# A change to a kernel

A Trainium2 kernel in raw Bass. Each change is traced through the code before it is run; then its result is given, and at the end why.

## The inputs

From the reference program:

~~~python
kernel_name = 'mk_prb_d1_jaxref_r4_80b870'
_drawn_inputs = setup_inputs
def setup_inputs(seed: int=0):
    np.random.seed(seed)
    _w = jnp.asarray
    def _L0_attn_setup():
        import jax, jax.numpy as jnp
        import numpy as np
        HEADS = 32
        key = jax.random.key(seed)
        ks = jax.random.split(key, 5)
        H = 1024
        B, S = (2, 512)
        w_scale = 1.0 / np.sqrt(H)
        return {'x': jax.random.normal(ks[0], (B, S, H), dtype=jnp.float32), 'attn_qkvw': jax.random.normal(ks[1], (H, 3 * H), dtype=jnp.float32) * w_scale, 'attn_qkvb': jax.random.normal(ks[2], (3 * H,), dtype=jnp.float32) * 0.02, 'attn_ow': jax.random.normal(ks[3], (H, H), dtype=jnp.float32) * w_scale, 'attn_ob': jax.random.normal(ks[4], (H,), dtype=jnp.float32) * 0.02}
    _L0_attn_in = _L0_attn_setup()
    def _L0_ffn_setup():
        import jax, jax.numpy as jnp
        import numpy as np
        IN_F = 1024
        OUT_F = 1024
        RANK = 8
        NUM_EXPERTS = 64
        TOP_K = 16
        ROUTER_DIM = 16
        ALPHA = 32
        SCALING = ALPHA / TOP_K
        BOTTLENECK = NUM_EXPERTS * RANK
        key = jax.random.key(seed)
        ks = jax.random.split(key, 5)
        x = jax.random.normal(ks[0], (4, 1024, IN_F), dtype=jnp.float32)
        bound_a = float(np.sqrt(6.0 / IN_F))
        A_w = jax.random.uniform(ks[1], (BOTTLENECK, IN_F), jnp.float32, -bound_a, bound_a)
        B_w = jax.random.normal(ks[2], (OUT_F, BOTTLENECK), dtype=jnp.float32) * 0.02
        Wq_w = jax.random.normal(ks[3], (ROUTER_DIM, IN_F), dtype=jnp.float32) * 0.02
        keys = jax.random.normal(ks[4], (NUM_EXPERTS, ROUTER_DIM), dtype=jnp.float32) * 0.01
        return {'x': x, 'A_w': A_w, 'B_w': B_w, 'Wq_w': Wq_w, 'keys': keys}
    _L0_ffn_in = _L0_ffn_setup()
    _d = {'L0_attn_x': _L0_attn_in['x'], 'L0_attn_attn_qkvw': _L0_attn_in['attn_qkvw'], 'L0_attn_attn_qkvb': _L0_attn_in['attn_qkvb'], 'L0_attn_attn_ow': _L0_attn_in['attn_ow'], 'L0_attn_attn_ob': _L0_attn_in['attn_ob'], 'L0_ffn_A_w': _L0_ffn_in['A_w'], 'L0_ffn_B_w': _L0_ffn_in['B_w'], 'L0_ffn_Wq_w': _L0_ffn_in['Wq_w'], 'L0_ffn_keys': _L0_ffn_in['keys']}
    _x0 = _d['L0_attn_x']
    _d['L0_attn_x'] = jax.random.normal(jax.random.fold_in(jax.random.key(seed), 1), (1, 2048, 1024), dtype=_x0.dtype)
    del _x0
    return _d
def setup_inputs(seed=0):
    import zlib
    import numpy as np
    out = dict(_drawn_inputs(seed))
    spreads = {}
    factors = {'L0_attn_attn_qkvb': 2.833, 'L0_attn_attn_ob': 2.885}
    for name, (base, spread) in spreads.items():
        noise = np.random.default_rng([zlib.crc32(name.encode()), seed]).standard_normal(out[name].shape)
        drawn = base * np.exp(spread * noise) if base else spread * noise
        out[name] = jnp.asarray(drawn.astype(out[name].dtype))
    for name, factor in factors.items():
        out[name] = (out[name] * factor).astype(out[name].dtype)
    return out
~~~

## The kernel

This version passes the check below. Parts that the changes do not touch are left out, as marked.

~~~python
from contextlib import ExitStack
import concourse.bass as bass
from concourse import mybir
F32 = mybir.dt.float32
F32R = mybir.dt.float32r
ALU = mybir.AluOpType
ACT = mybir.ActivationFunctionType
AX_X = mybir.AxisListType.X
P = 128
T = 2048
D = 1024
HEADS = 32
HD = D // HEADS
SCALE = HD ** -0.5
EPS = 1e-5
KT = D // P
TT = T // P
NQ = 512
QB = T // NQ
CHUNK = NQ // P
EXPERTS = 64
RANK = 8
BOTTLENECK = EXPERTS * RANK
ROUTER = 16
SCALING = 2.0
LOWEST = -3.0e38
ROUTER_BLOCK = 0
QK_BLOCKS = 2 * D // P
V_BLOCKS = D // P
Z_BLOCKS = BOTTLENECK // P
V0 = 1 + QK_BLOCKS
Z0 = V0 + V_BLOCKS
# ... lines 33 to 45 stand in the diff
    if isinstance(value, int) and value <= 0:
        return
    eng.wait_ge(sem, value)
def project_inputs(nc, x, wcat, keys_t, qk_scr, v_scr, gate_scr, cz_scr):
    with ExitStack() as ctx:
        def sb(name, shape, dt=F32):
            return ctx.enter_context(nc.sbuf_tensor(name, shape, dt))
        def sem(name):
            return ctx.enter_context(nc.semaphore(name))
        xhi = sb("xhi", [P, KT, T], F32R)
        xlo = sb("xlo", [P, KT, T], F32R)
        wraw = sb("wraw", [P, 2, WROW])
        whi = sb("whi", [P, 2, KT * P], F32R)
        wlo = sb("wlo", [P, 2, KT * P], F32R)
        ehi = sb("ehi", [P, 2, T])
        elo = sb("elo", [P, 2, T])
        stage = sb("stage", [P, 2 * T])
        ident = sb("ident", [P, P])
# ... lines 64 to 67 left out
        top = sb("top", [P, TT, 16])
        gsum = sb("gsum", [P, TT, 2])
        ps = ctx.enter_context(nc.psum_tensor("ps_a", [P, 8, NQ], F32))
        ps_flat = ps[:, :, :].rearrange("p b n -> p (b n)")
# ... lines 72 to 74 left out
        sc_flat = stage[:, T:T + TT * EXPERTS]
        sc = sc_flat.rearrange("p (t e) -> p t e", e=EXPERTS)
        left_flat = stage[:, T + TT * EXPERTS:T + 2 * TT * EXPERTS]
        left = left_flat.rearrange("p (t e) -> p t e", e=EXPERTS)
        gate_t = stage[0:EXPERTS, 0:T]
# ... lines 80 to 112 left out
        def product(blk, nb):
            return 2 * nb + blk + 1 if isinstance(blk, int) and blk < 2 else quarter(blk, nb)
        def hi_count(blk, nb):
            return 4 * blk + nb - 3
        def transposed(t):
            u = t % 2
            return ps[:, 4 + 2 * u:6 + 2 * u, :].rearrange("p b (k n) -> p (b k) n", n=P)
# ... lines 120 to 123 left out
        def _(sp):
            def load_w(blk, slot):
                sp.dma_start(wraw[:, slot, :], wcat[bass.ds(blk, 1), :, :].rearrange("a p n -> (a p) n")) \
                    .then_inc(w_loaded[slot], 16)
# ... lines 128 to 131 left out
            def store_qk(blk, u):
                row = (blk - 1) * P
                for part, ev in ((0, ehi), (1, elo)):
                    sp.dma_start(qk_scr[part, bass.ds(row, P), :], ev[:, u, :]).then_inc(stored[u], 16)
# ... lines 136 to 140 left out
            with sp.Fori(1, QB) as c:
                for t in range(CHUNK):
                    sp.wait_ge(xn_ready, CHUNK * c + t - CHUNK + 1)
                    sp.dma_start(x_in[:, t, :], x[bass.ds((CHUNK * c + t) * P, P), :]).then_inc(x_loaded[t], 16)
# ... lines 145 to 168 left out
            for b in range(Z_BLOCKS):
                blk, u = Z0 + b, b % 2
                sp.wait_ge(lo_done, quarter(blk, 3))
                for half in range(2):
                    c = slice(half * T // 2, (half + 1) * T // 2)
                    sp.dma_start(cz_scr[D + b * P:D + (b + 1) * P, c], elo[:, u, c]).then_inc(stored[u], 16)
# ... lines 175 to 180 left out
        def _(pool):
            pool.memset(ident[:, :], 0.0).then_inc(ident_done, 1)
# ... lines 183 to 194 left out
        def _(pe):
            pe.wait_ge(ident_done, 2)
            def transpose_x(c, half):
                for t in (2 * half, 2 * half + 1):
                    n = CHUNK * c + t
                    pe.wait_ge(xn_ready, n + 1)
                    wait(pe, xlo_done, n - 1)
                    for k in range(KT):
                        last = pe.transpose(ps[:, 4 + 2 * (t % 2) + k // 4, (k % 4) * P:(k % 4 + 1) * P],
                                            xn[:, t, k * P:(k + 1) * P], ident[:, :])
                    last.then_inc(xt_ready, 1)
            def project(slot, nb):
                n = 0
                tk = bass.ds(nb * NQ, NQ)
                for k in range(KT):
                    wk = slice(k * P, (k + 1) * P)
                    for w, xx in ((whi, xhi), (whi, xlo), (wlo, xhi)):
                        last = pe.matmul(ps_flat[:, tk], w[:, slot, wk], xx[:, k, tk],
                                         start=(n == 0), stop=(n == 3 * KT - 1))
                        n += 1
                last.then_inc(mm_ready, 1)
            def qk_block(u, blk):
                pe.wait_ge(wlo_done, blk + 1)
                for nb in range(QB):
                    wait(pe, lo_done, quarter(blk - 1, nb))
# ... lines 220 to 238 left out
            for t in range(TT):
                last = pe.matmul(ps[:, 6 + t // 8, (t % 8) * EXPERTS:(t % 8 + 1) * EXPERTS],
                                 qr_t[:, t * P:(t + 1) * P], keys[:, :], start=True, stop=True)
            last.then_inc(score_ready, 1)
            qk_block(1, 2)
            pe.wait_ge(gate_ready, 1)
            for t in range(TT):
                last = pe.transpose(ps[0:EXPERTS, 4 + t // 4, (t % 4) * P:(t % 4 + 1) * P], sc[:, t, :], ident[:, :])
            last.then_inc(gtr_ready, 1)
# ... lines 248 to 251 left out
            def transpose_v(u, blk, nb):
                pe.wait_ge(hi_done, hi_count(blk, nb))
                pe.wait_ge(lo_done, quarter(blk, nb) - 2)
                for t in range(4):
                    c = slice(nb * NQ + t * P, nb * NQ + (t + 1) * P)
                    last = pe.transpose(ps[:, 4 + nb % 2, t * P:(t + 1) * P], ehi[:, u, c], ident[:, :])
                last.then_inc(vtr_ready, 1)
# ... lines 259 to 271 left out
        def _(act):
            def round_w(blk, slot, loads):
                act.wait_ge(w_loaded[slot], 16 * loads)
                wait(act, mm_ready, product(blk - 2, 3) if not isinstance(blk, int) or blk >= 2 else 0)
                act.activation(whi[:, slot, :], wraw[:, slot, 0:KT * P], ACT.Copy).then_inc(whi_done, 1)
# ... lines 277 to 302 left out
            def part(i, rounded):
# ... lines 304 to 324 left out
        def _(dve):
            def normalise(c, half):
                for t in (2 * half, 2 * half + 1):
                    n = CHUNK * c + t
                    dve.wait_ge(x_loaded[t], 16 * (c + 1))
                    for part in range(2):
                        dve.bn_stats(stats[:, t, part, :], x_in[:, t, part * 512:(part + 1) * 512]) \
                            .then_inc(stats_done, 1)
                    dve.wait_ge(stats_done, 2 * n + 2)
                    dve.sem_inc(stats_seen, 1)
                    dve.bn_aggr(mv[:, t, :], stats[:, t, :, :]).then_inc(mean_done, 1)
                    dve.wait_ge(mean_done, n + 1)
                    dve.tensor_scalar(mv[:, t, 1:2], mv[:, t, 1:2], EPS, None, ALU.add).then_inc(var_ready, 1)
                for t in (2 * half, 2 * half + 1):
                    n = CHUNK * c + t
                    dve.wait_ge(std_ready, n + 1)
                    dve.reciprocal(std[:, t, 1:2], std[:, t, 0:1]).then_inc(rstd_done, 1)
                    dve.wait_ge(rstd_done, n + 1)
                    wait(dve, xt_ready, n - CHUNK + 1)
                    dve.tensor_scalar(xn[:, t, :], x_in[:, t, :], mv[:, t, 0:1], std[:, t, 1:2],
                                      ALU.subtract, ALU.mult).then_inc(xn_ready, 1)
# ... lines 346 to 359 left out
            with dve.Fori(1, QB) as c:
                normalise(c, 0)
                rest_x(c - 1, 1)
                normalise(c, 1)
                rest_x(c, 0)
                router_query(c - 1)
            rest_x(QB - 1, 1)
            router_query(QB - 1)
            def rest(u, blk):
                for nb in range(QB):
                    c = slice(nb * NQ, (nb + 1) * NQ)
                    dve.wait_ge(hi_done, hi_count(blk, nb))
                    dve.scalar_tensor_tensor(out=elo[:, u, c].bitcast(F32R), in0=ps[:, nb, :],
                                             scalar=wraw[:, (u + 1) % 2, KT * P:WROW], in1=ehi[:, u, c],
                                             op0=ALU.add, op1=ALU.subtract).then_inc(lo_done, 1)
# ... lines 375 to 379 left out
            def before():
                dve.wait_ge(top_step, steps[0])
            dve.wait_ge(score_ready, 1)
            done(dve.tensor_copy(sc_flat, ps[:, 6:8, :].rearrange("p b n -> p (b n)")))
            before()
            for t in range(TT):
                done(dve.max(top[:, t, 0:8], sc[:, t, :]))
            before()
            for t in range(TT):
                done(dve.match_replace(left[:, t, :], top[:, t, 0:8], sc[:, t, :], LOWEST))
            before()
            for t in range(TT):
                done(dve.max(top[:, t, 8:16], left[:, t, :]))
            before()
            for t in range(TT):
                done(dve.match_replace(left[:, t, :], top[:, t, 8:16], left[:, t, :], LOWEST))
            before()
            done(dve.tensor_tensor(left_flat, left_flat, sc_flat, ALU.not_equal))
            before()
            dve.tensor_tensor(sc, sc, top[:, :, 0:1].broadcast_to([P, TT, EXPERTS]), ALU.subtract) \
                .then_inc(shifted_ready, 1)
            dve.wait_ge(gexp_ready, 1)
            done(dve.tensor_tensor(sc_flat, sc_flat, left_flat, ALU.mult))
            before()
            done(dve.tensor_reduce(gsum[:, :, 0:1], sc, AX_X, ALU.add))
            before()
            done(dve.reciprocal(gsum[:, :, 1:2], gsum[:, :, 0:1]))
            before()
            done(dve.tensor_scalar(gsum[:, :, 0:1], gsum[:, :, 1:2], SCALING, None, ALU.mult))
            before()
            dve.tensor_tensor(sc, sc, gsum[:, :, 0:1].broadcast_to([P, TT, EXPERTS]), ALU.mult) \
# ... lines 411 to 413 left out
            dve.tensor_copy(gate_t, ps[0:EXPERTS, 4:8, :].rearrange("p b n -> p (b n)")).then_inc(gate_t_ready, 1)
            with dve.Fori(1, QK_BLOCKS // 2) as i:
# ... lines 416 to 418 left out
            with dve.Fori(QK_BLOCKS // 2, (QK_BLOCKS + V_BLOCKS) // 2) as i:
                for u, blk in pair(i):
                    dve.wait_ge(stored[u], 32 * i)
                    for nb in range(QB):
                        dve.wait_ge(vtr_ready, quarter(blk - V0, nb))
                        dve.tensor_copy(elo[:, u, nb * NQ:(nb + 1) * NQ], ps[:, 4 + nb % 2, :]).then_inc(lo_done, 1)
            for b in range(Z_BLOCKS):
                blk, u = Z0 + b, b % 2
                dve.wait_ge(stored[u], 32 * ((blk - 1) // 2))
                dve.wait_ge(gates_loaded[u], 16 * RANK * (b // 2 + 1))
                for nb in range(QB):
                    c = slice(nb * NQ, (nb + 1) * NQ)
                    dve.wait_ge(mm_ready, quarter(blk, nb))
                    dve.tensor_tensor(elo[:, u, c], ps[:, nb, :], gates[:, u, c], ALU.mult).then_inc(lo_done, 1)
def attend(nc, qk_scr, v_scr, recip_scr, cz_scr, w2, w_early, early_loaded):
    with ExitStack() as ctx:
        def sb(name, shape, dt=F32):
            return ctx.enter_context(nc.sbuf_tensor(name, shape, dt))
        def sem(name):
            return ctx.enter_context(nc.semaphore(name))
        kp = [sb(f"kp{s}", [P, T], F32R) for s in range(SLOTS)]
        qp = [sb(f"qp{s}", [P, T], F32R) for s in range(SLOTS)]
# ... lines 441 to 446 stand in the diff
        sums_q = sb("sums_q", [P, T // P])
        recip_q = sb("recip_q", [P, T // P])
# ... lines 449 to 460 stand in the diff
        v_loaded = [sem(f"v_loaded{s}") for s in range(SLOTS)]
        negmax_loaded = [sem(f"negmax_loaded{s}") for s in range(SLOTS)]
        st_ready = sem("st_ready")
# ... lines 464 to 472 stand in the diff
        sums_spread = sem("sums_spread")
        recip_done = sem("recip_done")
        recip_stored = sem("recip_stored")
# ... lines 476 to 535 stand in the diff
                        .then_inc(sums_spread, 16)
                sp.wait_ge(recip_done, h + 1)
                sp.dma_start(recip_scr.rearrange("(p c) -> p c", p=P), recip_q[:, :]).then_inc(recip_stored, 16)
                sp.wait_ge(recip_stored, 16 * (h + 1))
# ... lines 540 to 567 stand in the diff
        def _(pool):
            pool.memset(ident[:, :], 0.0).then_inc(ident_done, 1)
            pool.wait_ge(ident_done, 1)
            pool.affine_select(out=ident[:, :], in_=ident[:, :], compare_op=ALU.not_equal, fill=1.0,
                               base=0, pattern=[[-1, P]], channel_multiplier=1).then_inc(ident_done, 1)
            pool.memset(ones[:, :], 1.0).then_inc(ones_done, 1)
            for s in range(SLOTS):
# ... lines 575 to 768 stand in the diff
            return ctx.enter_context(nc.sbuf_tensor(name, shape, dt))
        def sem(name):
            return ctx.enter_context(nc.semaphore(name))
        whi = sb("w2hi", [P, OUT_KT, D], F32R)
        wlo = sb("w2lo", [P, OUT_KT, D], F32R)
        w_late = sb("w2_late", [P, OUT_KT - EARLY, D])
        craw = sb("craw", [P, 2, OUT_KT, P])
        chi = sb("chi", [P, 2, OUT_KT, P], F32R)
        clo = sb("clo", [P, 2, OUT_KT, P], F32R)
        xt = sb("xt", [P, 2, D])
        ob = sb("ob", [P, D])
        res = sb("res", [P, 2, D])
        ps = ctx.enter_context(nc.psum_tensor("ps_c", [P, 8, NQ], F32))
        w_loaded = [sem(f"w2_loaded{k}") for k in range(EARLY, OUT_KT)]
# ... lines 783 to 798 left out
        def _(sp):
            def load(i, u):
                tok = bass.ds((2 * i + u) * P, P)
                sp.dma_start(craw[:, u, :, :], cz_scr[:, tok].rearrange("(k p) t -> p k t", p=P)) \
                    .then_inc(c_loaded[u], 16)
                sp.dma_start(xt[:, u, :], x[tok, :]).then_inc(x_loaded[u], 16)
            load(0, 0)
# ... lines 806 to 808 left out
            load(0, 1)
            with sp.Fori(0, TT // 2 - 1) as i:
                for u in range(2):
# ... lines 812 to 814 left out
                    load(i + 1, u)
                    sp.dma_start(out[bass.ds((2 * i + u) * P, P), :], res[:, u, :]).then_inc(out_stored[u], 16)
            for u in range(2):
                n = TT - 1 + u
                sp.wait_ge(res_ready, n)
                sp.dma_start(out[(n - 1) * P:n * P, :], res[:, u, :]).then_inc(out_stored[u], 16)
            for u in range(2):
                sp.wait_ge(out_stored[u], 16 * TT // 2)
        @block.gpsimd
        def _(pool):
            pool.wait_ge(ob_loaded, 16)
            with pool.Fori(0, TT // 2) as i:
                for u in range(2):
                    pool.wait_ge(x_loaded[u], 16 * (i + 1))
                    pool.tensor_tensor(xt[:, u, :], xt[:, u, :], ob[:, :], ALU.add).then_inc(xb_done, 1)
        @block.tensor
        def _(pe):
            def tile(i, u, first=False):
                pe.wait_ge(chi_done, 2 * i + u + 1)
                pe.wait_ge(clo_done, 2 * i + u + 1)
                wait(pe, res_ready, 2 * i + u - 1)
                n = 0
                for k in range(OUT_KT):
                    if first:
                        pe.wait_ge(whi_done, k + 1)
                        pe.wait_ge(wlo_done, k + 1)
                    for c, w in ((chi, whi), (chi, wlo), (clo, whi)):
                        for b in range(2):
                            last = pe.matmul(ps[:, 2 * u + b, :], c[:, u, k, :], w[:, k, b * NQ:(b + 1) * NQ],
                                             start=(n == 0), stop=(n == 3 * OUT_KT - 1))
                        n += 1
                last.then_inc(mm_ready, 1)
            tile(0, 0, True)
            tile(0, 1)
            with pe.Fori(1, TT // 2) as i:
# ... lines 850 to 852 left out
        def _(act):
            def split(i, u):
                act.wait_ge(c_loaded[u], 16 * (i + 1))
                wait(act, mm_ready, 2 * i + u - 1)
                act.activation(chi[:, u, :, :], craw[:, u, :, :], ACT.Copy).then_inc(chi_done, 1)
            def split_w(k):
                act.wait_ge(early_loaded if k < EARLY else w_loaded[k - EARLY], 16)
                act.activation(whi[:, k, :], raw_w(k), ACT.Copy).then_inc(whi_done, 1)
# ... lines 861 to 870 left out
        def _(dve):
# ... lines 872 to 879 left out
            def finish(i, u):
                dve.wait_ge(mm_ready, 2 * i + u + 1)
                dve.wait_ge(xb_done, 2 * i + u + 1)
                wait(dve, out_stored[u], 16 * i)
                dve.tensor_tensor(res[:, u, :], ps[:, 2 * u:2 * u + 2, :].rearrange("p b n -> p (b n)"),
                                  xt[:, u, :], ALU.add).then_inc(res_ready, 1)
# ... lines 886 to 900 left out
def build(nc, x, wcat, keys_t, w2, bias, out):
    qk_scr = nc.dram_tensor("qk_scr", [2, 2 * D, T], F32, kind="Internal").ap()
    v_scr = nc.dram_tensor("v_scr", [V_BLOCKS, P, T], F32, kind="Internal").ap()
    gate_scr = nc.dram_tensor("gate_scr", [EXPERTS, T], F32, kind="Internal").ap()
    recip_scr = nc.dram_tensor("recip_scr", [T], F32, kind="Internal").ap()
    cz_scr = nc.dram_tensor("cz_scr", [D + BOTTLENECK, T], F32, kind="Internal").ap()
# ... lines 907 to 938 left out
~~~

## The check

Each version is built for the chip and then run in the instruction-level simulator with its race detector on. The run must end, and the outputs must be finite and agree with the reference within bounds. A version can fail by a data race, a semaphore race, a deadlock, NaN or inf, wrong values, a read of memory that it has not written, or a refusal by the build. The simulator fills memory that was never written with NaN and refuses most reads of bytes that still belong to an earlier tile.

## Change 1, to the kernel above

~~~diff
--- before.py
+++ after.py
@@ -33,13 +33,17 @@
 BLOCKS = Z0 + Z_BLOCKS
 WROW = KT * P + 1
 PACK = 3 * HD
-POOL_TILES = [0, 1, 2, 3, 4, 6, 7, 8, 9, 11, 12, 14]
+BASE_TILE = 0
+CHAIN_TILES = [2, 5, 8, 11, 14]
+POOL_TILES = [1, 3, 4, 6, 7, 9, 10, 12, 13, 15]
 LAST_POOL_TILES = [0, 1, 2, 3, 4, 6, 8, 10]
-POOL_OPS = len(POOL_TILES) - 1
-LEAD = 3
-POOL_SUMS_AT, TAKE_SUMS_AT, RECIPROCAL_AT, NORMALISE_AT = 3, 4, 8, 10
+LAST_ONES_TILES = [5, 7, 9, 11, 12, 13, 14, 15]
+LAST = HEADS - 1
+SLOTS = 3
 RING = 8
-SLOTS = 4
+LEAD = 4
+TRANSPOSED_AT = TT - LEAD + 1
+SUMS_AT, TAKE_SUMS_AT, RECIPROCAL_AT, NORMALISE_AT = 4, 5, 9, 10
 OUT_KT = KT + Z_BLOCKS
 EARLY = 6
 def wait(eng, sem, value):
@@ -441,6 +445,7 @@
         vh = [sb(f"vh{s}", [P, TT, HD]) for s in range(SLOTS)]
         probs = [sb(f"probs{s}", [P, T]) for s in range(RING)]
         psum_p = [sb(f"psum_p{s}", [P, T]) for s in range(2)]
+        psum_q = [sb(f"psum_q{s}", [P, T]) for s in range(2)]
         raw_ctx = [sb(f"raw_ctx{s}", [P, NQ]) for s in range(2)]
         out_ctx = [sb(f"out_ctx{s}", [P, NQ]) for s in range(2)]
         sums_b = sb("sums_b", [P, NQ])
@@ -449,12 +454,12 @@
         recip_b = sb("recip_b", [P, NQ])
         part_max = [sb(f"part_max{s}", [P, TT, QB]) for s in range(2)]
         row_max = [sb(f"row_max{s}", [P, TT]) for s in range(2)]
-        neg_max = [sb(f"neg_max{s}", [TT, P]) for s in range(SLOTS)]
+        neg_max = [sb(f"neg_max{s}", [TT, P]) for s in range(2)]
         ones = sb("ones", [P, HD])
         ident = sb("ident_b", [P, P])
         ps = ctx.enter_context(nc.psum_tensor("ps_b", [P, 8, NQ], F32))
-        ST_BANKS, MAX_BANKS = 2, 4
-        MAX_BANK, PV_BANK, SUM_BANK = 2, 6, 7
+        ST_BANKS, RING_BANKS = 3, 4
+        RING_BANK, PV_BANK = 3, 7
         ident_done = sem("b_ident_done")
         ones_done = sem("ones_done")
         kq_loaded = [sem(f"kq_loaded{s}") for s in range(SLOTS)]
@@ -464,9 +469,12 @@
         exp_done = sem("exp_done")
         pv_done = sem("pv_done")
         pool_done = sem("pool_done")
+        cleared = sem("cleared")
+        chained = sem("chained")
         mx_ready = sem("mx_ready")
         mx_free = sem("mx_free")
         rowmax_ready = sem("rowmax_ready")
+        neg_ready = sem("neg_ready")
         raw_done = sem("raw_done")
         sum_ready = sem("sum_ready")
         sums_taken = sem("sums_taken")
@@ -476,60 +484,82 @@
         recip_loaded = sem("recip_loaded")
         ctx_ready = sem("ctx_ready")
         ctx_stored = [sem("ctx_stored0"), sem("ctx_stored1")]
-        TRANSPOSED_AT = TT - LEAD
-        UNITS = QB * TT + 1
-        LAST = (HEADS // SLOTS - 1, SLOTS - 1)
-        def head(g, j, ahead=0):
-            return g + (j + ahead) // SLOTS, (j + ahead) % SLOTS
-        def number(g, j):
-            return SLOTS * g + j
-        def is_last(g, j):
-            return isinstance(g, int) and (g, j) == LAST
-        def st_bank(g, j, b):
-            return b % (QB if is_last(g, j) else ST_BANKS)
-        def target(g, j, t):
-            return (*head(g, j, 1 if t + LEAD < TT else 2), (t + LEAD) % TT)
-        def has_maxima(g, j, t):
-            return not isinstance(g, int) or number(*target(g, j, t)[:2]) < HEADS
-        def unit(g, j, t, b):
-            r = QB * (TT + LEAD) + 1 + QB * t + b + (1 if t > TRANSPOSED_AT else 0)
-            return SLOTS * UNITS * g + UNITS * j + r, (UNITS * j + r) % MAX_BANKS
-        def transposed_unit(g, j):
-            return unit(g, j, TRANSPOSED_AT, QB if has_maxima(g, j, TRANSPOSED_AT) else 0)
-        def tiles(g, j):
-            by_pool = LAST_POOL_TILES if is_last(g, j) else POOL_TILES
-            return by_pool, [t for t in range(TT) if t not in by_pool]
-        def pool_count(g, j, t):
-            return POOL_OPS * number(g, j) + max(1, tiles(g, j)[0].index(t))
-        def scheduled(engine, body):
-            body(-1, SLOTS - 1, False, False)
-            for j in range(SLOTS):
-                body(0, j, True, j > 0)
-            with engine.Fori(1, LAST[0]) as g:
-                for j in range(SLOTS):
-                    body(g, j, True, True)
-            for j in range(SLOTS):
-                body(LAST[0], j, True, True)
+        def target(h, t):
+            return (h + 1, t + LEAD) if t + LEAD < TT else (h + 2, t + LEAD - TT)
+        def has_maxima(h, t):
+            return target(h, t)[0] < HEADS
+        def first_step(h):
+            return 0 if h >= 0 else -LEAD
+        ring_order = []
+        for h in range(-1, HEADS):
+            for t in range(first_step(h), TT):
+                if has_maxima(h, t):
+                    ring_order += [("max", h, t, b) for b in range(QB)]
+                if t == SUMS_AT and h >= 1:
+                    ring_order.append(("sum", h - 1, 0, 0))
+                if t == TRANSPOSED_AT and h < LAST:
+                    ring_order.append(("flip", h + 1, 0, 0))
+        ring_order.append(("sum", LAST, 0, 0))
+        ring_place = {u: n for n, u in enumerate(ring_order)}
+        maxima_until = [0]
+        for u in ring_order:
+            maxima_until.append(maxima_until[-1] + (u[0] == "max"))
+        def ring_bank(u):
+            return RING_BANK + ring_place[u] % RING_BANKS
+        def maxima_count(u):
+            return maxima_until[ring_place[u] + 1]
+        def wait_ring(eng, u):
+            n = ring_place[u] - RING_BANKS
+            if n < 0:
+                return
+            kind, h = ring_order[n][:2]
+            if kind == "max":
+                eng.wait_ge(mx_free, maxima_until[n + 1])
+            elif kind == "sum":
+                eng.wait_ge(sums_taken, h + 1)
+            else:
+                eng.wait_ge(neg_ready, h + 1)
+        def pool_tiles(h):
+            return LAST_POOL_TILES if h == LAST else POOL_TILES
+        def pool_adds(h):
+            return (len(POOL_TILES) - 1) * h
+        def pool_count(h, t):
+            return pool_adds(h) + max(1, pool_tiles(h).index(t))
+        def chain_count(h, t):
+            return 16 * (len(CHAIN_TILES) * h + CHAIN_TILES.index(t) + 1)
+        def based(h, t):
+            return h < LAST and t == BASE_TILE
+        def slot(h, t):
+            return ((TT - 1) * h + t - (1 if h < LAST else 0)) % RING
+        def tile(h, t):
+            return psum_q[h % 2] if based(h, t) else probs[slot(h, t)]
+        previous = {}
+        held = {}
+        for h in range(HEADS):
+            for t in range(TT):
+                if not based(h, t):
+                    previous[h, t] = held.get(slot(h, t))
+                    held[slot(h, t)] = (h, t)
         block = ctx.enter_context(nc.Block())
         @block.sync
         def _(sp):
-            def load(g, j):
-                h = number(g, j)
+            def load(h):
+                s = h % SLOTS
                 q_row, k_row = h * HD, h * HD + D
                 for r, hl in enumerate((0, 1, 0)):
-                    sp.dma_start(kp[j][r * HD:(r + 1) * HD, :].bitcast(F32), qk_scr[hl, bass.ds(k_row, HD), :]) \
-                        .then_inc(kq_loaded[j], 16)
+                    sp.dma_start(kp[s][r * HD:(r + 1) * HD, :].bitcast(F32), qk_scr[hl, k_row:k_row + HD, :]) \
+                        .then_inc(kq_loaded[s], 16)
                 for r, hl in enumerate((0, 0, 1)):
-                    sp.dma_start(qp[j][r * HD:(r + 1) * HD, :].bitcast(F32), qk_scr[hl, bass.ds(q_row, HD), :]) \
-                        .then_inc(kq_loaded[j], 16)
-                src = v_scr[bass.ds(g, 1), :, :].rearrange("a p (t c) -> (a p) t c", c=P)[:, :, j * HD:(j + 1) * HD]
-                sp.dma_start(vh[j][:, :, :], src).then_inc(v_loaded[j], 16)
-            def load_negmax(g, j):
-                n, _ = transposed_unit(*head(g, j, -1))
-                sp.wait_ge(mx_free, n + 1)
-                sp.dma_start(qp[j][PACK:PACK + 1, :].bitcast(F32), neg_max[j][:, :]).then_inc(negmax_loaded[j], 16)
-            def invert_sums(g, j):
-                h = number(g, j)
+                    sp.dma_start(qp[s][r * HD:(r + 1) * HD, :].bitcast(F32), qk_scr[hl, q_row:q_row + HD, :]) \
+                        .then_inc(kq_loaded[s], 16)
+                c = h % 4 * HD
+                sp.dma_start(vh[s][:, :, :], v_scr[h // 4].rearrange("p (t c) -> p t c", c=P)[:, :, c:c + HD]) \
+                    .then_inc(v_loaded[s], 16)
+            def load_negmax(h):
+                s = h % SLOTS
+                sp.wait_ge(neg_ready, h + 1)
+                sp.dma_start(qp[s][PACK:PACK + 1, :].bitcast(F32), neg_max[h % 2][:, :]).then_inc(negmax_loaded[s], 16)
+            def invert_sums(h):
                 sp.wait_ge(sums_taken, h + 1)
                 for b in range(QB):
                     sp.dma_start(sums_q[b * HD:(b + 1) * HD, :], sums_b[b * HD:b * HD + 1, :]) \
@@ -540,28 +570,26 @@
                 for b in range(QB):
                     sp.dma_start(recip_b[b * HD:(b + 1) * HD, :],
                                  recip_scr[b * NQ:(b + 1) * NQ].partition_broadcast(HD)).then_inc(recip_loaded, 16)
-            def store_ctx(g, j):
-                h = number(g, j)
-                sp.wait_ge(ctx_ready, h + 1)
+            def store_ctx(h):
                 for b in range(QB):
-                    sp.dma_start(cz_scr[bass.ds(h * HD, HD), b * NQ:(b + 1) * NQ],
-                                 out_ctx[j % 2][b * HD:(b + 1) * HD, :]).then_inc(ctx_stored[j % 2], 16)
-            for j in range(SLOTS):
-                load(0, j)
+                    sp.wait_ge(ctx_ready, QB * (h + 1))
+                    sp.dma_start(cz_scr[h * HD:(h + 1) * HD, b * NQ:(b + 1) * NQ],
+                                 out_ctx[h % 2][b * HD:(b + 1) * HD, :]).then_inc(ctx_stored[h % 2], 16)
+            for h in range(SLOTS):
+                load(h)
             sp.dma_start(w_early[:, :, :], w2[0:EARLY * P, :].rearrange("(k p) n -> p k n", p=P)) \
                 .then_inc(early_loaded, 16)
-            def period(g, j, attends, before):
-                gb, jb = head(g, j, -1)
-                if before:
-                    sp.wait_ge(pv_done, 16 * number(g, j))
-                    if not isinstance(gb, int) or gb < LAST[0]:
-                        load(gb + 1, jb)
-                    invert_sums(gb, jb)
-                    store_ctx(gb, jb)
-                if not is_last(g, j):
-                    load_negmax(*head(g, j, 1))
-            scheduled(sp, period)
-            store_ctx(*LAST)
+            load_negmax(0)
+            for h in range(HEADS):
+                if h >= 1:
+                    sp.wait_ge(pv_done, TT * h)
+                    if h + 2 < HEADS:
+                        load(h + 2)
+                    invert_sums(h - 1)
+                    store_ctx(h - 1)
+                if h < LAST:
+                    load_negmax(h + 1)
+            store_ctx(LAST)
             for s in range(2):
                 sp.wait_ge(ctx_stored[s], 16 * QB * HEADS // 2)
         @block.gpsimd
@@ -575,194 +603,201 @@
                 pool.wait_ge(ones_done, s + 1)
                 pool.memset(kp[s][PACK:PACK + 1, :].bitcast(F32), 1.0).then_inc(ones_done, 1)
             pool.wait_ge(ones_done, SLOTS + 1)
-            def period(g, j):
-                h = number(g, j)
-                acc = psum_p[j % 2]
-                mine, _ = tiles(g, j)
-                wait(pool, sum_ready, h - 1)
-                for n, t in enumerate(mine[1:]):
-                    pool.wait_ge(exp_done, 64 * h + 4 * t + 4)
-                    if n:
-                        pool.wait_ge(pool_done, pool_count(g, j, mine[n]))
-                    pool.tensor_tensor(acc[:, :], (acc if n else probs[0])[:, :], probs[t % RING][:, :], ALU.add) \
-                        .then_inc(pool_done, 1)
-            for j in range(SLOTS):
-                period(0, j)
-            with pool.Fori(1, LAST[0]) as g:
-                for j in range(SLOTS):
-                    period(g, j)
-            for j in range(SLOTS):
-                period(LAST[0], j)
+            def add(h, t):
+                n = pool_tiles(h).index(t)
+                acc = psum_p[h % 2]
+                if n == 1:
+                    wait(pool, sum_ready, h - 1)
+                else:
+                    pool.wait_ge(pool_done, pool_adds(h) + n - 1)
+                pool.wait_ge(exp_done, 64 * h + 4 * t + 4)
+                first = acc if n > 1 else tile(h, pool_tiles(h)[0])
+                pool.tensor_tensor(acc[:, :], first[:, :], tile(h, t)[:, :], ALU.add).then_inc(pool_done, 1)
+            def chain(h, t):
+                if t == CHAIN_TILES[0]:
+                    pool.wait_ge(pv_done, TT * h + BASE_TILE + 1)
+                wait(pool, chained, chain_count(h, t) - 16)
+                pool.wait_ge(exp_done, 64 * h + 4 * t + 4)
+                pool.sem_inc(cleared, 1)
+                pool.dma_start(psum_q[h % 2][:, :], tile(h, t)[:, :], accum_op=ALU.add).then_inc(chained, 16)
+            for h in range(HEADS):
+                for t in range(TT):
+                    if h < LAST and t in CHAIN_TILES:
+                        chain(h, t)
+                    if t in pool_tiles(h)[1:]:
+                        add(h, t)
         @block.tensor
         def _(pe):
             pe.wait_ge(ident_done, 2)
             pe.wait_ge(ones_done, 1 + SLOTS)
-            def scores_t(g, j, t, b):
-                h = number(g, j)
-                banks = QB if is_last(g, j) else ST_BANKS
-                if banks == ST_BANKS or t:
-                    wait(pe, exp_done, 64 * h + 4 * t + b - banks + 1)
-                elif b < ST_BANKS:
-                    pe.wait_ge(exp_done, 64 * h + b - ST_BANKS + 1)
-                pe.matmul(ps[:, st_bank(g, j, b), :], kp[j][0:PACK + 1, t * P:(t + 1) * P],
-                          qp[j][0:PACK + 1, b * NQ:(b + 1) * NQ], start=True, stop=True).then_inc(st_ready, 1)
-            def scores(g, j, t, b):
-                gn, jn, tn = target(g, j, t)
-                n, bank = unit(g, j, t, b)
-                wait(pe, mx_free, n - MAX_BANKS + 1)
+            def scores_t(h, t, b):
+                n = 64 * h + 4 * t + b
+                s = h % SLOTS
+                wait(pe, exp_done, n - ST_BANKS + 1)
+                pe.matmul(ps[:, n % ST_BANKS, :], kp[s][0:PACK + 1, t * P:(t + 1) * P],
+                          qp[s][0:PACK + 1, b * NQ:(b + 1) * NQ], start=True, stop=True).then_inc(st_ready, 1)
+            def scores(h, t, b):
+                hn, tn = target(h, t)
+                s = hn % SLOTS
+                u = ("max", h, t, b)
+                wait_ring(pe, u)
                 if tn == 0 and b == 0:
-                    pe.wait_ge(kq_loaded[jn], 16 * 6 * (gn + 1))
-                pe.matmul(ps[:, MAX_BANK + bank, :], qp[jn][0:PACK, tn * P:(tn + 1) * P],
-                          kp[jn][0:PACK, b * NQ:(b + 1) * NQ], start=True, stop=True).then_inc(mx_ready, 1)
-            def transpose_max(g, j):
-                gn, jn = head(g, j, 1)
-                n, bank = transposed_unit(g, j)
-                pe.wait_ge(rowmax_ready, number(gn, jn) + 1)
-                pe.wait_ge(mx_free, n - MAX_BANKS + 1)
-                pe.transpose(ps[0:TT, MAX_BANK + bank, 0:P], row_max[jn % 2][:, :], ident[:, :]).then_inc(mx_ready, 1)
-            def values(g, j, t):
-                h = number(g, j)
+                    pe.wait_ge(kq_loaded[s], 16 * 6 * (hn // SLOTS + 1))
+                pe.matmul(ps[:, ring_bank(u), :], qp[s][0:PACK, tn * P:(tn + 1) * P],
+                          kp[s][0:PACK, b * NQ:(b + 1) * NQ], start=True, stop=True).then_inc(mx_ready, 1)
+            def transpose_max(h):
+                u = ("flip", h, 0, 0)
+                pe.wait_ge(rowmax_ready, h + 1)
+                wait_ring(pe, u)
+                pe.transpose(ps[0:TT, ring_bank(u), 0:P], row_max[h % 2][:, :], ident[:, :]).then_inc(mx_ready, 1)
+            def values(h, t):
                 pe.wait_ge(exp_done, 64 * h + 4 * t + 4)
                 if t == 0:
-                    pe.wait_ge(v_loaded[j], 16 * (g + 1))
+                    pe.wait_ge(v_loaded[h % SLOTS], 16 * (h // SLOTS + 1))
                     wait(pe, raw_done, h)
                 for b in range(QB):
-                    last = pe.matmul(ps[b * HD:(b + 1) * HD, PV_BANK, :], vh[j][:, t, :],
-                                     probs[t % RING][:, b * NQ:(b + 1) * NQ], start=(t == 0), stop=(t == TT - 1))
-                if t not in tiles(g, j)[1]:
+                    last = pe.matmul(ps[b * HD:(b + 1) * HD, PV_BANK, :], vh[h % SLOTS][:, t, :],
+                                     tile(h, t)[:, b * NQ:(b + 1) * NQ], start=(t == 0), stop=(t == TT - 1))
+                if not (h == LAST and t in LAST_ONES_TILES):
                     last.then_inc(pv_done, 1)
-            def sums(g, j, t):
-                mine = tiles(g, j)[1]
-                if t not in mine:
+            def sum_of(bank, data, start, stop):
+                for b in range(QB):
+                    last = pe.matmul(ps[b * HD:(b + 1) * HD, bank, :], ones[:, :], data[:, b * NQ:(b + 1) * NQ],
+                                     start=start, stop=stop)
+                return last
+            def sums(h):
+                u = ("sum", h, 0, 0)
+                wait_ring(pe, u)
+                pe.wait_ge(chained, chain_count(h, CHAIN_TILES[-1]))
+                sum_of(ring_bank(u), psum_q[h % 2], True, False)
+                pe.wait_ge(pool_done, pool_count(h, POOL_TILES[-1]))
+                sum_of(ring_bank(u), psum_p[h % 2], False, True).then_inc(sum_ready, 1)
+            def last_sums(t):
+                u = ("sum", LAST, 0, 0)
+                if t == LAST_ONES_TILES[0]:
+                    wait_ring(pe, u)
+                sum_of(ring_bank(u), tile(LAST, t), t == LAST_ONES_TILES[0], False).then_inc(pv_done, 1)
+            def step(h, t):
+                for b in range(QB):
+                    if h >= 0:
+                        scores_t(h, t, b)
+                    if has_maxima(h, t):
+                        scores(h, t, b)
+                if h < 0:
                     return
-                if t == mine[0]:
-                    wait(pe, sums_taken, number(g, j))
-                for b in range(QB):
-                    last = pe.matmul(ps[b * HD:(b + 1) * HD, SUM_BANK, :], ones[:, :],
-                                     probs[t % RING][:, b * NQ:(b + 1) * NQ], start=(t == mine[0]), stop=False)
-                last.then_inc(pv_done, 1)
-            def pool_sums(g, j):
-                h = number(g, j)
-                pe.wait_ge(pool_done, POOL_OPS * h + len(tiles(g, j)[0]) - 1)
-                for b in range(QB):
-                    last = pe.matmul(ps[b * HD:(b + 1) * HD, SUM_BANK, :], ones[:, :],
-                                     psum_p[j % 2][:, b * NQ:(b + 1) * NQ], start=False, stop=True)
-                last.then_inc(sum_ready, 1)
-            def period(g, j, attends, has_before):
-                gb, jb = head(g, j, -1)
-                if attends:
-                    pe.wait_ge(negmax_loaded[j], 16 * (g + 1))
-                for t in range(0 if attends else -LEAD, TT):
-                    late = (gb, jb, TT - 1) if t == 0 else (g, j, t - 1)
-                    has_late = has_before if t == 0 else attends
-                    for b in range(QB):
-                        if attends:
-                            scores_t(g, j, t, b)
-                        if has_maxima(g, j, t):
-                            scores(g, j, t, b)
-                    if has_late:
-                        values(*late)
-                        sums(*late)
-                    if t == POOL_SUMS_AT and has_before:
-                        pool_sums(gb, jb)
-                    if t == TRANSPOSED_AT and not is_last(g, j):
-                        transpose_max(g, j)
-            scheduled(pe, period)
-            values(*LAST, TT - 1)
-            sums(*LAST, TT - 1)
-            pool_sums(*LAST)
+                if t == 0 and h >= 1:
+                    values(h - 1, TT - 2)
+                    values(h - 1, TT - 1)
+                if h < LAST:
+                    if t % 2 == 0 and t >= 2:
+                        values(h, t - 2)
+                        values(h, t - 1)
+                elif t >= 1:
+                    values(h, t - 1)
+                    if t - 1 in LAST_ONES_TILES:
+                        last_sums(t - 1)
+                if t == SUMS_AT and h >= 1:
+                    sums(h - 1)
+            for h in range(-1, HEADS):
+                if h >= 0:
+                    pe.wait_ge(negmax_loaded[h % SLOTS], 16 * (h // SLOTS + 1))
+                for t in range(first_step(h), TT):
+                    step(h, t)
+                    if t == TRANSPOSED_AT and h < LAST:
+                        transpose_max(h + 1)
+            values(LAST, TT - 1)
+            last_sums(TT - 1)
+            pe.wait_ge(pool_done, pool_count(LAST, LAST_POOL_TILES[-1]))
+            sum_of(ring_bank(("sum", LAST, 0, 0)), psum_p[LAST % 2], False, True).then_inc(sum_ready, 1)
         @block.scalar
         def _(act):
-            def take_raw(g, j):
-                h = number(g, j)
-                act.wait_ge(pv_done, 16 * (h + 1))
-                wait(act, ctx_ready, h - 1)
-                act.activation(raw_ctx[j % 2][:, :], ps[:, PV_BANK, :], ACT.Copy).then_inc(raw_done, 1)
-            def take_sums(g, j):
-                h = number(g, j)
+            def take_raw(h):
+                act.wait_ge(pv_done, TT * (h + 1))
+                wait(act, ctx_ready, QB * (h - 1))
+                act.activation(raw_ctx[h % 2][:, :], ps[:, PV_BANK, :], ACT.Copy).then_inc(raw_done, 1)
+            def take_sums(h):
                 act.wait_ge(sum_ready, h + 1)
                 wait(act, sums_spread, 16 * QB * h)
-                act.activation(sums_b[:, :], ps[:, SUM_BANK, :], ACT.Copy).then_inc(sums_taken, 1)
-            def period(g, j, has_before=True):
-                h = number(g, j)
+                act.activation(sums_b[:, :], ps[:, ring_bank(("sum", h, 0, 0)), :], ACT.Copy).then_inc(sums_taken, 1)
+            def wait_tile(h, t):
+                if based(h, t):
+                    wait(act, sum_ready, h - 1)
+                    return
+                if previous[h, t] is None:
+                    return
+                hp, tp = previous[h, t]
+                act.wait_ge(pv_done, TT * hp + tp + 1)
+                if hp < LAST and tp in CHAIN_TILES:
+                    act.wait_ge(chained, chain_count(hp, tp))
+                elif tp in pool_tiles(hp):
+                    act.wait_ge(pool_done, pool_count(hp, tp))
+            for h in range(HEADS):
                 for t in range(TT):
-                    gr, jr = (g, j) if t >= RING else head(g, j, -1)
-                    tr = (t - RING) % TT
-                    if has_before or t >= RING:
-                        act.wait_ge(pv_done, 16 * h + t - RING + 1)
-                        if tr in tiles(gr, jr)[0]:
-                            act.wait_ge(pool_done, pool_count(gr, jr, tr))
+                    wait_tile(h, t)
                     for b in range(QB):
-                        act.wait_ge(st_ready, 64 * h + 4 * t + b + 1)
-                        act.activation(probs[t % RING][:, b * NQ:(b + 1) * NQ], ps[:, st_bank(g, j, b), :],
+                        n = 64 * h + 4 * t + b
+                        act.wait_ge(st_ready, n + 1)
+                        act.activation(tile(h, t)[:, b * NQ:(b + 1) * NQ], ps[:, n % ST_BANKS, :],
                                        ACT.Exp, scale=SCALE).then_inc(exp_done, 1)
-                        if t == 0 and b == 3 and has_before:
-                            take_raw(*head(g, j, -1))
-                        if t == TAKE_SUMS_AT and b == 3 and has_before:
-                            take_sums(*head(g, j, -1))
-            for j in range(SLOTS):
-                period(0, j, j > 0)
-            with act.Fori(1, LAST[0]) as g:
-                for j in range(SLOTS):
-                    period(g, j)
-            for j in range(SLOTS):
-                period(LAST[0], j)
-            take_raw(*LAST)
+                    if t == 0 and h >= 1:
+                        take_raw(h - 1)
+                    if t == TAKE_SUMS_AT and h >= 1:
+                        take_sums(h - 1)
+            take_raw(LAST)
         @block.vector
         def _(dve):
-            def take_max(g, j, t, b):
-                gn, jn, tn = target(g, j, t)
-                n, bank = unit(g, j, t, b)
-                dve.wait_ge(mx_ready, n + 1)
-                dve.tensor_reduce(part_max[jn % 2][:, tn, b:b + 1], ps[:, MAX_BANK + bank, :], AX_X, ALU.max) \
+            def take_max(h, t, b):
+                hn, tn = target(h, t)
+                u = ("max", h, t, b)
+                dve.wait_ge(mx_ready, maxima_count(u) + flips_before(u))
+                dve.tensor_reduce(part_max[hn % 2][:, tn, b:b + 1], ps[:, ring_bank(u), :], AX_X, ALU.max) \
                     .then_inc(mx_free, 1)
-            def take_transposed(g, j):
-                gn, jn = head(g, j, 1)
-                n, bank = transposed_unit(g, j)
-                wait(dve, negmax_loaded[jn], 16 * gn)
-                dve.wait_ge(mx_ready, n + 1)
-                dve.tensor_scalar(neg_max[jn][:, :].bitcast(F32R), ps[0:TT, MAX_BANK + bank, 0:P], -1.0, None,
-                                  ALU.mult).then_inc(mx_free, 1)
-            def reciprocal(g, j):
-                h = number(g, j)
+            def flips_before(u):
+                h, t = u[1:3]
+                return h + 1 + (1 if t > TRANSPOSED_AT else 0)
+            def take_transposed(h):
+                u = ("flip", h, 0, 0)
+                wait(dve, negmax_loaded[(h - 2) % SLOTS], 16 * ((h - 2) // SLOTS + 1) if h >= 2 else 0)
+                dve.wait_ge(mx_ready, maxima_count(u) + h + 1)
+                dve.tensor_scalar(neg_max[h % 2][:, :].bitcast(F32R), ps[0:TT, ring_bank(u), 0:P], -1.0, None,
+                                  ALU.mult).then_inc(neg_ready, 1)
+            def reciprocal(h):
                 dve.wait_ge(sums_spread, 16 * QB * (h + 1))
                 wait(dve, recip_stored, 16 * h)
                 dve.reciprocal(recip_q[:, :], sums_q[:, :]).then_inc(recip_done, 1)
-            def normalise(g, j):
-                h = number(g, j)
-                dve.wait_ge(raw_done, h + 1)
-                if is_last(g, j):
-                    dve.wait_ge(sum_ready, h + 1)
-                    dve.wait_ge(ctx_ready, h)
-                    dve.reciprocal(recip_b[:, :], ps[:, SUM_BANK, :]).then_inc(recip_done, 1)
-                    dve.wait_ge(recip_done, h + 1)
-                else:
-                    dve.wait_ge(recip_loaded, 16 * QB * (h + 1))
-                wait(dve, ctx_stored[j % 2], 16 * QB * (2 * g + j // 2))
-                dve.tensor_tensor(out_ctx[j % 2][:, :], raw_ctx[j % 2][:, :], recip_b[:, :], ALU.mult) \
+            def normalise(h, part):
+                c = slice(part * P, (part + 1) * P)
+                if part == 0:
+                    dve.wait_ge(raw_done, h + 1)
+                    if h < LAST:
+                        dve.wait_ge(recip_loaded, 16 * QB * (h + 1))
+                    else:
+                        dve.wait_ge(recip_done, h + 1)
+                    wait(dve, ctx_stored[h % 2], 16 * QB * (h // 2))
+                dve.tensor_tensor(out_ctx[h % 2][:, c], raw_ctx[h % 2][:, c], recip_b[:, c], ALU.mult) \
                     .then_inc(ctx_ready, 1)
-            def row_maxima(g, j):
-                gn, jn = head(g, j, 1)
-                n, _ = unit(g, j, TRANSPOSED_AT - 1, QB - 1)
-                dve.wait_ge(mx_free, n + 1)
-                dve.tensor_reduce(row_max[jn % 2][:, :], part_max[jn % 2][:, :, :], AX_X, ALU.max) \
+            def row_maxima(h):
+                dve.wait_ge(mx_free, 64 * (h + 1))
+                dve.tensor_reduce(row_max[h % 2][:, :], part_max[h % 2][:, :, :], AX_X, ALU.max) \
                     .then_inc(rowmax_ready, 1)
-            def period(g, j, attends, has_before):
-                last = is_last(g, j)
-                for t in range(0 if attends else -LEAD, TT):
+            for h in range(-1, HEADS):
+                for t in range(first_step(h), TT):
                     for b in range(QB):
-                        if has_maxima(g, j, t):
-                            take_max(g, j, t, b)
-                    if t == RECIPROCAL_AT and has_before:
-                        reciprocal(*head(g, j, -1))
-                    if t == NORMALISE_AT and has_before:
-                        normalise(*head(g, j, -1))
-                    if t == TRANSPOSED_AT - 1 and not last:
-                        row_maxima(g, j)
-                    if t == TRANSPOSED_AT and not last:
-                        take_transposed(g, j)
-            scheduled(dve, period)
-            normalise(*LAST)
+                        if has_maxima(h, t):
+                            take_max(h, t, b)
+                        if b == 1 and h >= 1 and 0 <= t - NORMALISE_AT < QB:
+                            normalise(h - 1, t - NORMALISE_AT)
+                    if t == RECIPROCAL_AT and h >= 1:
+                        reciprocal(h - 1)
+                    if target(h, t)[1] == TT - 1 and h < LAST:
+                        row_maxima(h + 1)
+                    if t == TRANSPOSED_AT and h < LAST:
+                        take_transposed(h + 1)
+            dve.wait_ge(sum_ready, HEADS)
+            dve.wait_ge(ctx_ready, QB * LAST)
+            dve.reciprocal(recip_b[:, :], ps[:, ring_bank(("sum", LAST, 0, 0)), :]).then_inc(recip_done, 1)
+            for part in range(QB):
+                normalise(LAST, part)
 def project_output(nc, x, w2, bias, cz_scr, w_early, early_loaded, out):
     with ExitStack() as ctx:
         def sb(name, shape, dt=F32):
~~~

### Trace

1. Hunks in diff order.
 - Constants: base tile 0, CHAIN_TILES (5), POOL_TILES (10), SLOTS 4→3, LEAD 3→4, TRANSPOSED_AT=13.
 - Buffers: new `psum_q` (two); `neg_max` cut to two.
 - PSUM: score banks 0-2, ring banks 3-6, PV bank 7.
 - Semaphores: new `cleared`, `chained`, `neg_ready`.
 - Helpers: `ring_order`, `slot`, `tile` and `previous` replace the counting formulas.
 - SP: unrolled over heads, three slots, stores wait on four `ctx_ready` counts per head.
 - Pool: adds plus accumulating DMAs into `psum_q`.
 - PE: paired `values`, sums from `psum_q` and `psum_p`.
 - ACT: `wait_tile`. DVE: `normalise` in four parts.

2. Space. `attend` loses one kp, one qp and one vh (8+8+2 KiB) and gains two `psum_q` (16 KiB). The total falls slightly, so it fits if the former did.

3. Tile cover. {0}, {2,5,8,11,14} and {1,3,4,6,7,9,10,12,13,15} make 16 distinct tiles. For head 31, {0,1,2,3,4,6,8,10} and {5,7,9,11,12,13,14,15} also make 16. No probability is lost or counted twice.

4. Probability ring. For h<31, tiles 1..15 take positions 15h+0..14 mod 8. Head 31 takes 465+t, which continues from head 30's last position, 464. The previous holder of (h,9) is (h,1); of (h,1) it is (h-1,8); of (31,0) it is (30,8). ACT waits `pv_done` ≥ 16hp+tp+1, and also `chained` or `pool_done` for the second reader. Tile 1 is read by the add at tile 3: `pool_count(h,1)` = 9h+max(1,0) = 9h+1, and add(h,3) has index 1, the first of nine. Head 31's ones tiles increment `pv_done` only in `last_sums`, after both PE reads. Each reader is covered.

5. Is `psum_q` overwritten while `values(h,0)` reads it? ACT writes the base tile; PE reads it as tile(h,0). The first accumulate, at t=2, follows `pool.wait_ge(pv_done, TT * h + BASE_TILE + 1)`, which is 16h+1, and `exp_done` 64h+12, which covers the base exps. Later accumulates wait for the preceding one by `chain_count(h, t) - 16`. The Trainium skill (DMA page) warns that another access between the accumulate's read and write can be lost, and that only the full 16 means landed. Here one accumulate is in flight at a time: (0,2) waits 0, (0,5) waits 16, (1,2) waits 80. Reuse by head h+2 waits `sum_ready` ≥ h+1, raised after `sums(h)`, which itself waited `chained` 80(h+1). Closed.

6. Is the accumulate legal? Pool issues it, and the DMA page places accumulate on SWDGE only. Source and destination are F32 [128,2048], distinct tensors, with no destination element repeated. `cleared` is only incremented, and `sem_inc` is also used as `dve.sem_inc(stats_seen, 1)`. The `accum_op` keyword is a builder matter that the printed lines do not settle; the operands themselves obey the rules.

7. Pool adds. add(h,3) reads tiles 1 and 3 after exp 64h+16 and `sum_ready` ≥ h-1, so `sums(h-2)` has finished with `psum_p`. Index n waits `pool_done` ≥ 9h+n-1. The last, tile 15, gives 9h+9, the value PE waits on. Head 31 ends at 279+7 through LAST_POOL_TILES.

8. Ring order against PE issue order. Each step issues its maxima, then `sums(h-1)` at t=4; the flip follows step 13. `ring_order` appends in that order. Head -1 runs t=-4..15: tiles 0..15 of head 0 at t=-4..11, then head 1's tiles 0..3. Head 30 has maxima to t=11, then flip 31, sum 30, sum 31. `mx_ready` for a max counts maxima plus h+1 flips, one more past t=13; at t=13 the flip has not been issued. For (-1,14,0) that is 73 maxima plus 1. `mx_free` now counts maxima only, and `row_maxima(h)` waits 64(h+1), reached at t=11 of the preceding head. The counts agree.

9. Can the shared ring lock up? After sum(h-1) at t=4, the unit four later is max(h,5,3), which waits `sums_taken` ≥ h. ACT takes the sums after exp(h,5,3). PE issues `scores_t(h,5,3)` before `scores(h,5,3)` inside the b loop, so ACT can reach it. The sums need only head h-1's exps, adds and DMAs. After the flip, max(h,14,3) waits `neg_ready` h+2; DVE issues `take_transposed` right after the t=13 maxima, and its own `negmax_loaded` wait is for head h-1, already attended. Sum 31's unit four back is max(30,11,2), long free. No cycle there.

10. Can delayed `values` lock up? At (h,0) PE issues values 14 and 15 of head h-1, then `take_raw` follows exp(h,0). `values(h,0)` at step 2 waits `raw_done` h. For head 31 it comes at step 1: `scores_t(31,1,3)` needs only exp(31,1,0), after `take_raw(30)`, whose `pv_done` 496 comes from step 0. Around tile 9, ACT needs values(h,1) from step 2 and add(h,3); Pool's preceding chain needs values(h,0), also step 2. All are issued well before. It drains.

11. Score and PV banks. `scores_t` n writes bank n%3 after `exp_done` ≥ n-2, so exp n-3 has finished. Bank 7 restarts after `raw_done`. Ring reuse waits the matching reader: `mx_free`, `sums_taken` or `neg_ready`. No two engines share a bank. Each of the four column groups has its own quadrant, so `start=True` for one b does not clear another's bits under the PSUM page's zero-region rule. The split psum_q/psum_p group has True then False in one bank and quadrant.

12. Three slots. `load(h+2)` overwrites slot (h-1)%3 after `pv_done` 16h. By then all score, maxima and value reads of head h-1 are done, since matmuls complete in order. Head 3 loads in SP iteration 1 and PE first needs it at (1,12), waiting 16·6·2. The last load is head 31 at h=29. `load_negmax(h+1)` writes the row of head h-2's slot, finished. `neg_max[h%2]` is rewritten only after head h-2's load, by the wait on `(h - 2) % SLOTS`.

13. Normalisation. `reciprocal(h-1)` is at t=9, parts at t=10..13. SP meanwhile needs only `sums_taken` and `recip_done`, so DVE's wait on `recip_loaded` does not hold its own supplier. Parts are 128 columns, four cover 512. `ctx_ready` rises four per head; `take_raw(h)` waits 4(h-1), stores wait 4(h+1), `out_ctx` waits 64·(h//2). SP's store of head h precedes the next write of `recip_b`. The end: `ctx_ready` 124, `sum_ready` 32, then `recip_done` 31+1=32 before the product. Values are complete.

14. Semaphore reuse. Each multi-DMA batch on `kq_loaded`, `recip_loaded`, `sums_spread` and `ctx_stored` is waited in full before the next on that semaphore is issued; `chained` is serial. No partial count can meet a wait.

15. No fault was found. The riskiest new access is the DMA read-modify-write of `psum_q[h % 2]`, closed by `pool.wait_ge(pv_done, TT * h + BASE_TILE + 1)` and `wait(pool, chained, chain_count(h, t) - 16)`. The residual doubt is the builder's and simulator's handling of the accumulating DMA. The forecast is a pass.

Verdict before the run: it passes the check (chance of passing: 85 in 100).

### Result

The version passed the check. It also gave the right result on a Trainium2 chip.

## Why change 1 passed

A near version failed with a semaphore race:

~~~text
SemaphoreRace: PE (I-5470) waits for semaphore $153 chained >= 80, which can be met by Pool (I-3427) (incremented it to 80) and also by Pool (I-3434) (incremented it to 96): on hardware the wait may pass after either.
~~~

From that version to this one:

~~~diff
--- before.py
+++ after.py
@@ -617,6 +617,5 @@
                 if t == CHAIN_TILES[0]:
                     pool.wait_ge(pv_done, TT * h + BASE_TILE + 1)
-                else:
-                    pool.wait_ge(chained, chain_count(h, t) - 16)
+                wait(pool, chained, chain_count(h, t) - 16)
                 pool.wait_ge(exp_done, 64 * h + 4 * t + 4)
                 pool.sem_inc(cleared, 1)
~~~

The change holds. Its most exposed point is `chained`, one semaphore shared by all accumulating DMAs and awaited by PE in `sums(h)`.

In the near version, the first chained tile of a head waited for `pv_done` and `exp_done`, but not for `chained`. The other tiles waited for the preceding `chained` count. `chain(1, 2)` could therefore be issued once `pv_done` reached 17 and `exp_done` 76, while the DMA of tile 14 of head 0 might still be in flight. Both add 16 to `chained`. PE's wait for 80 in `sums(0)` could then be filled partly by the later DMA.

The message says this: `chained >= 80` "can be met by" Pool I-3427 (to 80) and I-3434 (to 96). These are likely `chain(0, 14)` and `chain(1, 2)`, since `chain_count` gives 80 and 96.

The passing version runs `wait(pool, chained, chain_count(h, t) - 16)` for every tile. For (1,2) this waits for 96 - 16 = 80, so the earlier DMA has fully landed before the next is issued. For (0,2) the value is 0 and the helper returns.

The deciding rule is in the message, and the Trainium skill's DMA page agrees: increments of two DMAs in flight on one semaphore can fill a count before the earlier one has landed. The two heads use different `psum_q` buffers, so the danger is PE reading head 0's sum early. The near version on a chip is not run.

The trace in hindsight. Steps 5 and 14 decided it: (1,2) waits 80, and `chained` is serial. That is the protection which the near version lacks across heads.

Three wordings are false.
- Step 9, "The sums need only head h-1's exps, adds and DMAs": `sums(h-1)` also calls `wait_ring`, which waits on `mx_free` for max(h,4,0), or at h=31 for max(30,11,1). PE has already issued that maximum and DVE frees it, so the conclusion stands.
- Step 11, "No two engines share a bank": PE writes banks 0 to 7, ACT reads banks 0 to 2 and 7, and DVE and ACT read ring banks. Waits separate the accesses.
- Step 13, SP "needs only `sums_taken` and `recip_done`": the printed code also waits for `pv_done` 16h and `recip_stored`. Neither depends on the DVE product, so the conclusion stands.

Step 2 rests on the former version fitting. Step 6 left the builder's treatment of `accum_op` open. The simulator pass settles the build, and the stated chip run shows a right result there.

To carry over. When a chain of DMAs counts on one semaphore, check that the first DMA of each new group is issued only after the previous group's full count has been reached, or after every wait for that count has passed, even when the groups write different buffers.
